# A change to a kernel

A Trainium2 kernel in Tile. Each change is traced through the code before it is run; then its result is given, and at the end why.

## The inputs

From the reference program:

~~~python
kernel_name = 'mk_cond_resid_d2_seqx_r2_5c0246'
~~~

The reference program's inputs, by name, type and shape:

~~~text
x: float32 [64, 128, 512]
cond_1024: float32 [64, 512]
L0_cond_W_f: float32 [512, 512]
L0_cond_b_f: float32 [512]
L0_cond_W_i: float32 [512, 512]
L0_cond_b_i: float32 [512]
L0_cond_W_h: float32 [512, 512]
L0_cond_b_h: float32 [512]
L1_cond_W_z: float32 [512, 512]
L1_cond_U_z: float32 [512, 512]
L1_cond_C_z: float32 [512, 512]
L1_cond_b_z: float32 [512]
L1_cond_W_r: float32 [512, 512]
L1_cond_U_r: float32 [512, 512]
L1_cond_C_r: float32 [512, 512]
L1_cond_b_r: float32 [512]
L1_cond_W: float32 [512, 512]
L1_cond_U: float32 [512, 512]
L1_cond_C: float32 [512, 512]
L1_cond_b: float32 [512]
~~~

## The kernel

This version passes the check below.

~~~python
from contextlib import ExitStack
import concourse.bass as bass
import concourse.tile as tile
from concourse import mybir
from concourse.masks import make_identity
from concourse._compat import with_exitstack
F32 = mybir.dt.float32
AF = mybir.ActivationFunctionType
ALU = mybir.AluOpType
PSUM = bass.MemoryType.PSUM
P = 128
@with_exitstack
def kernel_body(
    ctx: ExitStack,
    tc: tile.TileContext,
    x: bass.AP,
    cond: bass.AP,
    W_f: bass.AP,
    b_f: bass.AP,
    W_i: bass.AP,
    b_i: bass.AP,
    W_h: bass.AP,
    b_h: bass.AP,
    W_z: bass.AP,
    U_z: bass.AP,
    C_z: bass.AP,
    b_z: bass.AP,
    W_r: bass.AP,
    U_r: bass.AP,
    C_r: bass.AP,
    b_r: bass.AP,
    W: bass.AP,
    U: bass.AP,
    C_h: bass.AP,
    b: bass.AP,
    out: bass.AP,
):
    nc = tc.nc
    B, S, D = x.shape
    K = D // P
    GB = 4
    NG = B // GB
    NT = GB * S
    TB = P // GB
    Q = 4
    C = P // Q
    SB = B // 2
    EPS = 1e-8
    const = ctx.enter_context(tc.tile_pool(name="const", bufs=1))
    wpool = ctx.enter_context(tc.tile_pool(name="wpool", bufs=1))
    work = ctx.enter_context(tc.tile_pool(name="work", bufs=2))
    psum = ctx.enter_context(tc.tile_pool(name="psum", bufs=2, space=PSUM))
    ident = const.tile([P, P], F32, name="ident")
    make_identity(nc, ident)
    zeros = const.tile([P, S], F32, name="zeros")
    nc.vector.memset(zeros, 0.0)
    ones = const.tile([1, B], F32, name="ones")
    nc.vector.memset(ones, 1.0)
    x2T = const.tile([P, K, S, B], F32, name="x2T")
    def of_group(g, ks, ts=slice(0, S)):
        return x2T[:, ks, ts, g * GB : (g + 1) * GB]
    def transposed(dst, rows, n=P, m=K):
        tp = psum.tile([P, m, n], F32, tag="tp", name="tp")
        for k in range(m):
            nc.tensor.transpose(tp[:, k, :], rows[:, k * P : (k + 1) * P], ident[:n, :n])
        if len(dst.shape) == 4:
            tp = tp.rearrange("p m (t b) -> p m t b", b=dst.shape[-1])
        nc.scalar.copy(dst, tp)
    W0T = []
    W0 = wpool.tile([P, 3, K, D], F32, tag="wb", name="W0")
    for name, w in (("wf", W_f), ("wi", W_i), ("wh", W_h)):
        t = W0[:, len(W0T)]
        for c in range(K):
            rows = work.tile([P, D], F32, tag="x", bufs=4, name=f"{name}_{c}")
            nc.sync.dma_start(rows, w[c * P : (c + 1) * P, :])
            transposed(t[:, :, c * P : (c + 1) * P], rows)
        W0T.append(t)
    bias0 = work.tile([3 * K, P], F32, tag="f", name="bias0")
    for n, v in enumerate((b_f, b_i, b_h)):
        nc.sync.dma_start(bias0[n * K : (n + 1) * K, :], v.rearrange("(c p) -> c p", p=P))
    biasT = const.tile([P, 1, 3 * K], F32, name="biasT")
    transposed(biasT, bias0, n=3 * K, m=1)
    cond_sb = work.tile([B, D], F32, tag="x", bufs=4, name="cond_sb")
    nc.sync.dma_start(cond_sb, cond)
    condT = const.tile([P, K, B], F32, name="condT")
    transposed(condT, cond_sb, n=B)
    def load_group(g):
        for tb in range(S // TB):
            rows = work.tile([P, D], F32, tag="x", bufs=4, name=f"x_{g}_{tb}")
            nc.sync.dma_start(
                rows,
                x[g * GB : (g + 1) * GB, tb * TB : (tb + 1) * TB, :].rearrange("b t d -> t b d"),
            )
            transposed(of_group(g, slice(0, K), slice(tb * TB, (tb + 1) * TB)), rows)
    def layer0_chunk(g, c):
        ps = []
        for n in range(3):
            p = psum.tile([P, NT], F32, tag=f"p{n}", name=f"p{n}_{g}_{c}")
            for k in range(K):
                nc.tensor.matmul(
                    p,
                    lhsT=W0T[n][:, k, c * P : (c + 1) * P],
                    rhs=of_group(g, k),
                    start=(k == 0),
                    stop=(k == K - 1),
                )
            ps.append(p)
        f = work.tile([P, NT], F32, tag="f", name=f"f_{g}_{c}")
        i = work.tile([P, NT], F32, tag="i", name=f"i_{g}_{c}")
        h = work.tile([P, NT], F32, tag="h", bufs=5, name=f"h_{g}_{c}")
        nc.scalar.activation(f, ps[0], AF.Sigmoid, bias=biasT[:, 0, c : c + 1])
        nc.scalar.activation(i, ps[1], AF.Sigmoid, bias=biasT[:, 0, K + c : K + c + 1])
        nc.vector.scalar_tensor_tensor(h, f, EPS, i, ALU.add, ALU.add)
        nc.vector.reciprocal(h, h)
        nc.gpsimd.tensor_tensor(f, f, h, ALU.mult)
        nc.gpsimd.tensor_tensor(i, i, h, ALU.mult)
        nc.scalar.activation(f, f, AF.Copy, bias=EPS)
        nc.vector.scalar_tensor_tensor(
            i, ps[2], biasT[:, 0, 2 * K + c : 2 * K + c + 1], i, ALU.add, ALU.mult
        )
        fb, ib, hb = (t.rearrange("p (t b) -> p b t", b=GB) for t in (f, i, h))
        for b in range(GB):
            nc.vector.tensor_tensor_scan(
                hb[:, b, ::-1], fb[:, b, ::-1], zeros, 1.0, ALU.mult, ALU.add
            )
        nc.vector.tensor_tensor(i, i, h, ALU.mult)
        for b in range(GB):
            nc.vector.tensor_tensor_scan(hb[:, b, :], ib[:, b, :], zeros, 0.0, ALU.add, ALU.add)
        for b in range(GB):
            n = g * GB + b
            nc.vector.tensor_tensor_scan(
                fb[:, b, :], fb[:, b, :], zeros, condT[:, c, n : n + 1], ALU.mult, ALU.add
            )
        nc.gpsimd.tensor_tensor(h, h, f, ALU.add)
        return h
    GATES = range(3)
    def load_weights(tag, name, ws):
        t = wpool.tile([P, K, 3, D], F32, tag=tag, name=name)
        for n, w in enumerate(ws):
            nc.sync.dma_start(t[:, :, n, :], w.rearrange("(k p) e -> p k e", p=P))
        return t
    def part(w, q):
        return w.rearrange("p g (j q c) -> p g j q c", q=Q, c=C)[:, :, :, q, :]
    def conditioning():
        cw = load_weights("wa", "cw", (C_r, C_z, C_h))
        brows = []
        for n, b_ in enumerate((b_r, b_z, b)):
            brow = work.tile([1, 1, D], F32, tag="x", bufs=4, name=f"brow{n}")
            nc.sync.dma_start(brow, b_.rearrange("(o g e) -> o g e", o=1, g=1))
            brows.append(brow)
        vs = []
        for s in range(2):
            p = psum.tile([P, 3, P], F32, tag="tp", name=f"pv{s}")
            for k in range(K):
                for q in range(Q):
                    nc.tensor.matmul(
                        p[q * SB : (q + 1) * SB],
                        lhsT=condT[:, k, s * SB : (s + 1) * SB],
                        rhs=part(cw[:, k], q),
                        start=(k == 0),
                        stop=False,
                    )
            for n in GATES:
                for q in range(Q):
                    nc.tensor.matmul(
                        p[q * SB : (q + 1) * SB, n],
                        lhsT=ones[:, :SB],
                        rhs=part(brows[n], q),
                        start=False,
                        stop=(n == 2),
                    )
            v = const.tile([P, 3, P], F32, name=f"v{s}")
            nc.scalar.copy(v, p)
            vs.append(v)
        return vs
    load_group(0)
    for g in range(NG):
        if g + 1 < NG:
            load_group(g + 1)
        hidden = []
        for c in range(K):
            hidden.append(layer0_chunk(g, c))
        for c in range(K):
            xc = of_group(g, c)
            nc.gpsimd.tensor_tensor(
                xc, xc, hidden[c].rearrange("p (t b) -> p t b", b=GB), ALU.add
            )
        if g == 0:
            vs = conditioning()
    w_x = load_weights("wa", "w_x", (W_r, W_z, W))
    w_s = load_weights("wb", "w_s", (U_r, U_z, U))
    def pin(instruction):
        return tc.keep_in_program_order(instruction)
    def matmuls(p, lhsT, w, gates, start, stop):
        for k in range(K):
            for q in range(Q):
                pin(
                    nc.tensor.matmul(
                        p[q * SB : (q + 1) * SB, gates],
                        lhsT=lhsT(k),
                        rhs=part(w[:, k, gates], q),
                        start=(start and k == 0),
                        stop=(stop and k == K - 1),
                        skip_group_check=True,
                    )
                )
    RZ, HH = slice(0, 2), slice(2, 3)
    out_parts = out.rearrange("b t (j q c) -> q b t j c", q=Q, c=C)
    out_parts = out.rearrange("b t (j q c) -> q b t j c", q=Q, c=C)
    class Stream:
        def __init__(self, s):
            self.s = s
            self.v = vs[s]
            self.batches = slice(s * SB, (s + 1) * SB)
            self.next_p = None
            self.h = self.hT = None
            self.outs = []
        def x_part(self, t):
            p = psum.tile([P, 3, P], F32, tag=f"p{self.s}", name=f"g{self.s}_{t}")
            matmuls(
                p,
                lambda k: x2T[:, k, t, self.batches],
                w_x,
                slice(0, 3),
                start=True,
                stop=(t == 0),
            )
            self.next_p = p
        def gates(self, t):
            self.p = self.next_p
            tile_ = work.tile([P, 4, P], F32, tag="f", name=f"rz{self.s}_{t}")
            self.rz = tile_[:, 0:2]
            self.rhT = tile_[:, 3]
            rh = tile_[:, 2]
            if t > 0:
                matmuls(
                    self.p,
                    lambda k: self.hT[:, k * SB : (k + 1) * SB],
                    w_s,
                    RZ,
                    start=False,
                    stop=False,
                )
            pin(nc.vector.tensor_tensor(self.rz, self.p[:, RZ], self.v[:, RZ], ALU.add))
            pin(nc.scalar.activation(self.rz, self.rz, AF.Sigmoid))
            if t > 0:
                pin(nc.vector.tensor_tensor(rh, self.rz[:, 0], self.h, ALU.mult))
                pin(nc.vector.transpose(self.rhT, rh))
        def new_state(self, t):
            r, z = self.rz[:, 0], self.rz[:, 1]
            if t > 0:
                pin(nc.gpsimd.tensor_scalar(r, z, -1.0, 1.0, ALU.mult, ALU.add))
                pin(nc.gpsimd.tensor_tensor(r, r, self.h, ALU.mult))
                matmuls(
                    self.p,
                    lambda k: self.rhT[:, k * SB : (k + 1) * SB],
                    w_s,
                    HH,
                    start=False,
                    stop=True,
                )
            tile_ = work.tile([P, 4, P], F32, tag="h", bufs=5, name=f"h{self.s}_{t}")
            h, hh = tile_[:, 0], tile_[:, 3]
            pin(nc.vector.tensor_tensor(hh, self.p[:, 2], self.v[:, 2], ALU.add))
            pin(nc.scalar.activation(hh, hh, AF.Tanh))
            if t > 0:
                pin(nc.vector.tensor_tensor(hh, hh, z, ALU.mult))
                pin(nc.vector.tensor_tensor(h, hh, r, ALU.add))
            else:
                pin(nc.vector.tensor_tensor(h, hh, z, ALU.mult))
            self.h, self.hT, self.oT = h, tile_[:, 1], tile_[:, 2]
            pin(nc.vector.transpose(self.hT, h))
            pin(
                nc.gpsimd.tensor_tensor(
                    self.oT.rearrange("p (k b) -> p k b", k=K),
                    self.hT.rearrange("p (k b) -> p k b", k=K),
                    x2T[:, :, t, self.batches],
                    ALU.add,
                )
            )
        def store(self, t):
            if t % 4 == 0:
                self.o = work.tile([P, 4, P], F32, tag="x", bufs=4, name=f"o{self.s}_{t}")
            pin(nc.vector.transpose(self.o[:, t % 4], self.oT))
            if t % 4 == 3:
                for q in range(Q):
                    nc.sync.dma_start(
                        out_parts[q, self.batches, t - 3 : t + 1],
                        self.o[q * SB : (q + 1) * SB].rearrange("b t (j c) -> b t j c", c=C),
                    )
    streams = [Stream(s) for s in range(2)]
    for st in streams:
        st.x_part(0)
    for t in range(S):
        for st in streams:
            st.gates(t)
            if t > 0:
                st.store(t - 1)
            if t + 1 < S:
                st.x_part(t + 1)
            st.new_state(t)
    for st in streams:
        st.store(S - 1)
_INS = [
    "x", "cond_1024",
    "L0_cond_W_f", "L0_cond_b_f", "L0_cond_W_i", "L0_cond_b_i", "L0_cond_W_h", "L0_cond_b_h",
    "L1_cond_W_z", "L1_cond_U_z", "L1_cond_C_z", "L1_cond_b_z",
    "L1_cond_W_r", "L1_cond_U_r", "L1_cond_C_r", "L1_cond_b_r",
    "L1_cond_W", "L1_cond_U", "L1_cond_C", "L1_cond_b",
]
_OUTS = [((64, 128, 512), "float32")]
def kernel(**inputs):
    import numpy as _np
    import concourse.bacc as _bacc
    import concourse.tile as _tile
    from concourse import mybir as _mybir
    from concourse.bass_utils import run_bass_kernel_spmd as _run
    nc = _bacc.Bacc("TRN2", target_bir_lowering=False, num_devices=1)
    arrays, args = {}, []
    for name in _INS:
        a = _np.ascontiguousarray(inputs[name])
        arrays[f"in_{name}_dram"] = a
        args.append(nc.dram_tensor(f"in_{name}_dram", a.shape, _mybir.dt.from_np(a.dtype), kind="ExternalInput").ap())
    for i, (shape, dtype) in enumerate(_OUTS):
        dt = _mybir.dt.from_np(_np.dtype(dtype))
        args.append(nc.dram_tensor(f"out_{i}_dram", shape, dt, kind="ExternalOutput").ap())
    with _tile.TileContext(nc) as tc:
        kernel_body(tc, *args)
    r = _run(nc, [arrays], core_ids=[0])
    got = tuple(r.results[0][f"out_{i}_dram"] for i in range(len(_OUTS)))
    return got[0]
~~~

## The check

Each version is built for the chip and then run in the instruction-level simulator with its race detector on. The run must end, and the outputs must be finite and agree with the reference within bounds. A version can fail by a data race, a semaphore race, a deadlock, NaN or inf, wrong values, a read of memory that it has not written, or a refusal by the build. The simulator fills memory that was never written with NaN and refuses most reads of bytes that still belong to an earlier tile. Tile gives a tile its slot at its first write; tiles of one tag take their slots in the order in which the code first writes them, while other ready work may be reordered; a deadlock over slots is found when the kernel is built.

## Change 1, to the kernel above

~~~diff
--- before.py
+++ after.py
@@ -42,155 +42,200 @@
     NG = B // GB
     NT = GB * S
     TB = P // GB
+    S1 = S + 1
+    NP = GB * S1 + 1
     Q = 4
     C = P // Q
     SB = B // 2
     EPS = 1e-8
     const = ctx.enter_context(tc.tile_pool(name="const", bufs=1))
     wpool = ctx.enter_context(tc.tile_pool(name="wpool", bufs=1))
-    work = ctx.enter_context(tc.tile_pool(name="work", bufs=2))
+    work = ctx.enter_context(tc.tile_pool(name="work", bufs=1))
     psum = ctx.enter_context(tc.tile_pool(name="psum", bufs=2, space=PSUM))
-    ident = const.tile([P, P], F32, name="ident")
-    make_identity(nc, ident)
-    zeros = const.tile([P, S], F32, name="zeros")
-    nc.vector.memset(zeros, 0.0)
-    ones = const.tile([1, B], F32, name="ones")
-    nc.vector.memset(ones, 1.0)
+    def pin(instruction):
+        return tc.keep_in_program_order(instruction)
     x2T = const.tile([P, K, S, B], F32, name="x2T")
     def of_group(g, ks, ts=slice(0, S)):
         return x2T[:, ks, ts, g * GB : (g + 1) * GB]
-    def transposed(dst, rows, n=P, m=K):
+    w_rows = wpool.tile([P, K, 3, D], F32, tag="wa", name="w_rows")
+    def load_w_rows(c, n):
+        nc.sync.dma_start(w_rows[:, c, n, :], (W_f, W_i, W_h)[n][c * P : (c + 1) * P, :])
+    x_rows = {}
+    def load_x(g, tb, tag="x", bufs=2):
+        rows = work.tile([P, D], F32, tag=tag, bufs=bufs, name=f"x_{g}_{tb}")
+        nc.sync.dma_start(
+            rows,
+            x[g * GB : (g + 1) * GB, tb * TB : (tb + 1) * TB, :].rearrange("b t d -> t b d"),
+        )
+        x_rows[g, tb] = rows
+    load_w_rows(0, 0)
+    for tb in range(K):
+        load_x(0, tb, tag="h", bufs=4)
+    load_w_rows(0, 1)
+    load_w_rows(0, 2)
+    bias0 = const.tile([3 * K, P], F32, name="bias0")
+    for n, v in enumerate((b_f, b_i, b_h)):
+        nc.sync.dma_start(bias0[n * K : (n + 1) * K, :], v.rearrange("(c p) -> c p", p=P))
+    cond_sb = work.tile([B, D], F32, tag="x", bufs=2, name="cond_sb")
+    nc.sync.dma_start(cond_sb, cond)
+    for c in range(1, K):
+        for n in range(3):
+            load_w_rows(c, n)
+    ident = const.tile([P, P], F32, name="ident")
+    make_identity(nc, ident)
+    ones = const.tile([1, SB], F32, name="ones")
+    nc.gpsimd.memset(ones, 1.0)
+    fs = [const.tile([P, NP], F32, name=f"f{n}") for n in range(2)]
+    is_ = [const.tile([P, NP], F32, name=f"i{n}") for n in range(2)]
+    inner = const.tile([P, NP], F32, name="inner")
+    border = const.tile([P, NP], F32, name="border")
+    first = const.tile([P, NP], F32, name="first")
+    for t in (*fs, *is_, border, first):
+        nc.gpsimd.memset(t, 0.0)
+    nc.vector.memset(inner, 1.0)
+    nc.vector.memset(inner[:, 0:NP:S1], 0.0)
+    nc.gpsimd.memset(border[:, 0:NP:S1], 1.0)
+    def by_batch(t):
+        return t[:, 1:NP].rearrange("p (b t) -> p b t", t=S1)[:, :, :S]
+    def transposed(dst, rows, n=P, m=K, copy=nc.scalar.copy):
         tp = psum.tile([P, m, n], F32, tag="tp", name="tp")
         for k in range(m):
-            nc.tensor.transpose(tp[:, k, :], rows[:, k * P : (k + 1) * P], ident[:n, :n])
+            pin(nc.tensor.transpose(tp[:, k, :], rows[:, k * P : (k + 1) * P], ident[:n, :n]))
         if len(dst.shape) == 4:
             tp = tp.rearrange("p m (t b) -> p m t b", b=dst.shape[-1])
-        nc.scalar.copy(dst, tp)
-    W0T = []
-    W0 = wpool.tile([P, 3, K, D], F32, tag="wb", name="W0")
-    for name, w in (("wf", W_f), ("wi", W_i), ("wh", W_h)):
-        t = W0[:, len(W0T)]
-        for c in range(K):
-            rows = work.tile([P, D], F32, tag="x", bufs=4, name=f"{name}_{c}")
-            nc.sync.dma_start(rows, w[c * P : (c + 1) * P, :])
-            transposed(t[:, :, c * P : (c + 1) * P], rows)
-        W0T.append(t)
-    bias0 = work.tile([3 * K, P], F32, tag="f", name="bias0")
-    for n, v in enumerate((b_f, b_i, b_h)):
-        nc.sync.dma_start(bias0[n * K : (n + 1) * K, :], v.rearrange("(c p) -> c p", p=P))
+        pin(copy(dst, tp))
+    W0 = [wpool.tile([P, 3, K, P], F32, tag=f"wb{c}", name=f"W0_{c}") for c in range(K)]
+    def w0_transposed(c, n, copy=nc.scalar.copy):
+        transposed(W0[c][:, n], w_rows[:, c, n, :], copy=copy)
+    def x_transposed(g, tb, copy=nc.scalar.copy):
+        ts = slice(tb * TB, (tb + 1) * TB)
+        transposed(of_group(g, slice(0, K), ts), x_rows.pop((g, tb)), copy=copy)
+    w0_transposed(0, 0)
+    for tb in range(K):
+        x_transposed(0, tb, copy=(nc.vector.tensor_copy, nc.scalar.copy)[tb % 2])
     biasT = const.tile([P, 1, 3 * K], F32, name="biasT")
-    transposed(biasT, bias0, n=3 * K, m=1)
-    cond_sb = work.tile([B, D], F32, tag="x", bufs=4, name="cond_sb")
-    nc.sync.dma_start(cond_sb, cond)
     condT = const.tile([P, K, B], F32, name="condT")
-    transposed(condT, cond_sb, n=B)
-    def load_group(g):
-        for tb in range(S // TB):
-            rows = work.tile([P, D], F32, tag="x", bufs=4, name=f"x_{g}_{tb}")
-            nc.sync.dma_start(
-                rows,
-                x[g * GB : (g + 1) * GB, tb * TB : (tb + 1) * TB, :].rearrange("b t d -> t b d"),
-            )
-            transposed(of_group(g, slice(0, K), slice(tb * TB, (tb + 1) * TB)), rows)
-    def layer0_chunk(g, c):
-        ps = []
-        for n in range(3):
-            p = psum.tile([P, NT], F32, tag=f"p{n}", name=f"p{n}_{g}_{c}")
-            for k in range(K):
+    hidden = {}
+    def gate(g, c, n):
+        p = psum.tile([P, NT], F32, tag=f"p{n}", name=f"p{n}_{g}_{c}")
+        for k in range(K):
+            pin(
                 nc.tensor.matmul(
                     p,
-                    lhsT=W0T[n][:, k, c * P : (c + 1) * P],
+                    lhsT=W0[c][:, n, k, :],
                     rhs=of_group(g, k),
                     start=(k == 0),
                     stop=(k == K - 1),
                 )
-            ps.append(p)
-        f = work.tile([P, NT], F32, tag="f", name=f"f_{g}_{c}")
-        i = work.tile([P, NT], F32, tag="i", name=f"i_{g}_{c}")
-        h = work.tile([P, NT], F32, tag="h", bufs=5, name=f"h_{g}_{c}")
-        nc.scalar.activation(f, ps[0], AF.Sigmoid, bias=biasT[:, 0, c : c + 1])
-        nc.scalar.activation(i, ps[1], AF.Sigmoid, bias=biasT[:, 0, K + c : K + c + 1])
-        nc.vector.scalar_tensor_tensor(h, f, EPS, i, ALU.add, ALU.add)
-        nc.vector.reciprocal(h, h)
-        nc.gpsimd.tensor_tensor(f, f, h, ALU.mult)
-        nc.gpsimd.tensor_tensor(i, i, h, ALU.mult)
-        nc.scalar.activation(f, f, AF.Copy, bias=EPS)
-        nc.vector.scalar_tensor_tensor(
-            i, ps[2], biasT[:, 0, 2 * K + c : 2 * K + c + 1], i, ALU.add, ALU.mult
+            )
+        return p.rearrange("p (t b) -> p b t", b=GB)
+    def add_hidden(g, c):
+        xc = of_group(g, c)
+        h = by_batch(hidden.pop((g, c)))
+        pin(nc.gpsimd.tensor_tensor(xc, xc, h.rearrange("p b t -> p t b"), ALU.add))
+    def chunk_products(g, c):
+        f, i = fs[c % 2], is_[c % 2]
+        fb, ib = by_batch(f), by_batch(i)
+        p = gate(g, c, 0)
+        if g == 0 and c == 0:
+            transposed(biasT, bias0, n=3 * K, m=1)
+        pin(nc.scalar.activation(fb, p, AF.Sigmoid, bias=biasT[:, 0, c : c + 1]))
+        if g == 0 and c == 0:
+            w0_transposed(c, 1)
+        p = gate(g, c, 1)
+        pin(nc.scalar.activation(ib, p, AF.Sigmoid, bias=biasT[:, 0, K + c : K + c + 1]))
+        if g == 0 and c == 0:
+            w0_transposed(c, 2)
+            transposed(condT, cond_sb, n=B)
+        if g == 0 and c + 1 < K:
+            for n in range(3):
+                w0_transposed(c + 1, n)
+        if g + 1 < NG:
+            x_transposed(g + 1, c)
+        return gate(g, c, 2)
+    def chunk_norm(g, c):
+        f, i = fs[c % 2], is_[c % 2]
+        h = work.tile([P, NP], F32, tag="h", bufs=4, name=f"h_{g}_{c}")
+        hidden[g, c] = h
+        pin(nc.vector.scalar_tensor_tensor(h, f, EPS, i, ALU.add, ALU.add))
+        pin(nc.vector.reciprocal(h, h))
+        pin(nc.gpsimd.tensor_tensor(i, i, h, ALU.mult))
+        pin(nc.vector.tensor_tensor(f, f, h, ALU.mult))
+        fb = by_batch(f)
+        pin(nc.scalar.activation(fb, fb, AF.Copy, bias=EPS))
+        pin(
+            nc.gpsimd.tensor_copy(
+                first[:, 0 : NP - 1 : S1], condT[:, c, g * GB : (g + 1) * GB]
+            )
         )
-        fb, ib, hb = (t.rearrange("p (t b) -> p b t", b=GB) for t in (f, i, h))
-        for b in range(GB):
+    def chunk_scaled(g, c, p):
+        f, i, h = fs[c % 2], is_[c % 2], hidden[g, c]
+        bias = biasT[:, 0, 2 * K + c : 2 * K + c + 1]
+        ib = by_batch(i)
+        pin(nc.vector.scalar_tensor_tensor(ib, p, bias, ib, ALU.add, ALU.mult))
+        pin(
             nc.vector.tensor_tensor_scan(
-                hb[:, b, ::-1], fb[:, b, ::-1], zeros, 1.0, ALU.mult, ALU.add
-            )
-        nc.vector.tensor_tensor(i, i, h, ALU.mult)
-        for b in range(GB):
-            nc.vector.tensor_tensor_scan(hb[:, b, :], ib[:, b, :], zeros, 0.0, ALU.add, ALU.add)
-        for b in range(GB):
-            n = g * GB + b
-            nc.vector.tensor_tensor_scan(
-                fb[:, b, :], fb[:, b, :], zeros, condT[:, c, n : n + 1], ALU.mult, ALU.add
-            )
-        nc.gpsimd.tensor_tensor(h, h, f, ALU.add)
-        return h
+                h[:, ::-1], f[:, ::-1], border[:, ::-1], 0.0, ALU.mult, ALU.add
+            )
+        )
+        pin(nc.vector.tensor_tensor(i, i, h, ALU.mult))
+    def chunk_sums(g, c):
+        f, i, h = fs[c % 2], is_[c % 2], hidden[g, c]
+        pin(nc.vector.tensor_tensor_scan(i, inner, i, 0.0, ALU.mult, ALU.add))
+        pin(nc.vector.tensor_tensor_scan(h, f, first, 0.0, ALU.mult, ALU.add))
+    def chunk_hidden(g, c):
+        i, h = is_[c % 2], hidden[g, c]
+        if c == K - 1:
+            for c_ in range(K - 1):
+                add_hidden(g, c_)
+        pin(nc.gpsimd.tensor_tensor(h, i, h, ALU.add))
+        if c == K - 1:
+            add_hidden(g, c)
     GATES = range(3)
-    def load_weights(tag, name, ws):
-        t = wpool.tile([P, K, 3, D], F32, tag=tag, name=name)
+    def load_weights(name, ws):
+        t = wpool.tile([P, K, 3, D], F32, tag="wa", name=name)
         for n, w in enumerate(ws):
             nc.sync.dma_start(t[:, :, n, :], w.rearrange("(k p) e -> p k e", p=P))
         return t
     def part(w, q):
         return w.rearrange("p g (j q c) -> p g j q c", q=Q, c=C)[:, :, :, q, :]
     def conditioning():
-        cw = load_weights("wa", "cw", (C_r, C_z, C_h))
-        brows = []
+        cw = load_weights("cw", (C_r, C_z, C_h))
+        ps = [psum.tile([P, 3, P], F32, tag="tp", name=f"pv{s}") for s in range(2)]
+        for s in range(2):
+            for k in range(K):
+                for q in range(Q):
+                    pin(
+                        nc.tensor.matmul(
+                            ps[s][q * SB : (q + 1) * SB],
+                            lhsT=condT[:, k, s * SB : (s + 1) * SB],
+                            rhs=part(cw[:, k], q),
+                            start=(k == 0),
+                            stop=False,
+                        )
+                    )
         for n, b_ in enumerate((b_r, b_z, b)):
-            brow = work.tile([1, 1, D], F32, tag="x", bufs=4, name=f"brow{n}")
+            brow = work.tile([1, 1, D], F32, tag="x", bufs=2, name=f"brow{n}")
             nc.sync.dma_start(brow, b_.rearrange("(o g e) -> o g e", o=1, g=1))
-            brows.append(brow)
+            for s in range(2):
+                for q in range(Q):
+                    pin(
+                        nc.tensor.matmul(
+                            ps[s][q * SB : (q + 1) * SB, n],
+                            lhsT=ones,
+                            rhs=part(brow, q),
+                            start=False,
+                            stop=(n == 2),
+                        )
+                    )
         vs = []
         for s in range(2):
-            p = psum.tile([P, 3, P], F32, tag="tp", name=f"pv{s}")
-            for k in range(K):
-                for q in range(Q):
-                    nc.tensor.matmul(
-                        p[q * SB : (q + 1) * SB],
-                        lhsT=condT[:, k, s * SB : (s + 1) * SB],
-                        rhs=part(cw[:, k], q),
-                        start=(k == 0),
-                        stop=False,
-                    )
-            for n in GATES:
-                for q in range(Q):
-                    nc.tensor.matmul(
-                        p[q * SB : (q + 1) * SB, n],
-                        lhsT=ones[:, :SB],
-                        rhs=part(brows[n], q),
-                        start=False,
-                        stop=(n == 2),
-                    )
             v = const.tile([P, 3, P], F32, name=f"v{s}")
-            nc.scalar.copy(v, p)
+            pin(nc.scalar.copy(v, ps[s]))
             vs.append(v)
         return vs
-    load_group(0)
-    for g in range(NG):
-        if g + 1 < NG:
-            load_group(g + 1)
-        hidden = []
-        for c in range(K):
-            hidden.append(layer0_chunk(g, c))
-        for c in range(K):
-            xc = of_group(g, c)
-            nc.gpsimd.tensor_tensor(
-                xc, xc, hidden[c].rearrange("p (t b) -> p t b", b=GB), ALU.add
-            )
-        if g == 0:
-            vs = conditioning()
-    w_x = load_weights("wa", "w_x", (W_r, W_z, W))
-    w_s = load_weights("wb", "w_s", (U_r, U_z, U))
-    def pin(instruction):
-        return tc.keep_in_program_order(instruction)
+    RZ, HH = slice(0, 2), slice(2, 3)
+    out_parts = out.rearrange("b t (j q c) -> q b t j c", q=Q, c=C)
     def matmuls(p, lhsT, w, gates, start, stop):
         for k in range(K):
             for q in range(Q):
@@ -198,25 +243,25 @@
                     nc.tensor.matmul(
                         p[q * SB : (q + 1) * SB, gates],
                         lhsT=lhsT(k),
-                        rhs=part(w[:, k, gates], q),
+                        rhs=part(w[k][:, gates], q),
                         start=(start and k == 0),
                         stop=(stop and k == K - 1),
                         skip_group_check=True,
                     )
                 )
-    RZ, HH = slice(0, 2), slice(2, 3)
-    out_parts = out.rearrange("b t (j q c) -> q b t j c", q=Q, c=C)
-    out_parts = out.rearrange("b t (j q c) -> q b t j c", q=Q, c=C)
     class Stream:
         def __init__(self, s):
             self.s = s
             self.v = vs[s]
             self.batches = slice(s * SB, (s + 1) * SB)
-            self.next_p = None
+            self.p = {}
             self.h = self.hT = None
-            self.outs = []
+            self.rz = fs[s][:, : 4 * P].rearrange("p (n e) -> p n e", e=P)
         def x_part(self, t):
+            if t >= S:
+                return
             p = psum.tile([P, 3, P], F32, tag=f"p{self.s}", name=f"g{self.s}_{t}")
+            self.p[t] = p
             matmuls(
                 p,
                 lambda k: x2T[:, k, t, self.batches],
@@ -225,62 +270,50 @@
                 start=True,
                 stop=(t == 0),
             )
-            self.next_p = p
         def gates(self, t):
-            self.p = self.next_p
-            tile_ = work.tile([P, 4, P], F32, tag="f", name=f"rz{self.s}_{t}")
-            self.rz = tile_[:, 0:2]
-            self.rhT = tile_[:, 3]
-            rh = tile_[:, 2]
+            p, rz, rh, rhT = self.p[t], self.rz[:, 0:2], self.rz[:, 2], self.rz[:, 3]
             if t > 0:
+                hT = self.hT
                 matmuls(
-                    self.p,
-                    lambda k: self.hT[:, k * SB : (k + 1) * SB],
-                    w_s,
-                    RZ,
-                    start=False,
-                    stop=False,
-                )
-            pin(nc.vector.tensor_tensor(self.rz, self.p[:, RZ], self.v[:, RZ], ALU.add))
-            pin(nc.scalar.activation(self.rz, self.rz, AF.Sigmoid))
+                    p, lambda k: hT[:, k * SB : (k + 1) * SB], w_s, RZ, start=False, stop=True
+                )
+            pin(nc.vector.tensor_tensor(rz, p[:, RZ], self.v[:, RZ], ALU.add))
+            pin(nc.scalar.activation(rz, rz, AF.Sigmoid))
             if t > 0:
-                pin(nc.vector.tensor_tensor(rh, self.rz[:, 0], self.h, ALU.mult))
-                pin(nc.vector.transpose(self.rhT, rh))
+                pin(nc.vector.tensor_tensor(rh, rz[:, 0], self.h, ALU.mult))
+                pin(nc.vector.transpose(rhT, rh))
         def new_state(self, t):
-            r, z = self.rz[:, 0], self.rz[:, 1]
+            p, r, z, rhT = self.p.pop(t), self.rz[:, 0], self.rz[:, 1], self.rz[:, 3]
             if t > 0:
                 pin(nc.gpsimd.tensor_scalar(r, z, -1.0, 1.0, ALU.mult, ALU.add))
                 pin(nc.gpsimd.tensor_tensor(r, r, self.h, ALU.mult))
                 matmuls(
-                    self.p,
-                    lambda k: self.rhT[:, k * SB : (k + 1) * SB],
-                    w_s,
-                    HH,
-                    start=False,
-                    stop=True,
-                )
-            tile_ = work.tile([P, 4, P], F32, tag="h", bufs=5, name=f"h{self.s}_{t}")
-            h, hh = tile_[:, 0], tile_[:, 3]
-            pin(nc.vector.tensor_tensor(hh, self.p[:, 2], self.v[:, 2], ALU.add))
+                    p, lambda k: rhT[:, k * SB : (k + 1) * SB], w_s, HH, start=False, stop=True
+                )
+            tile_ = work.tile([P, 4, P], F32, tag="h", bufs=4, name=f"h{self.s}_{t}")
+            h, hT, oT, hh = (tile_[:, n] for n in range(4))
+            pin(nc.vector.tensor_tensor(hh, p[:, 2], self.v[:, 2], ALU.add))
             pin(nc.scalar.activation(hh, hh, AF.Tanh))
             if t > 0:
                 pin(nc.vector.tensor_tensor(hh, hh, z, ALU.mult))
                 pin(nc.vector.tensor_tensor(h, hh, r, ALU.add))
             else:
                 pin(nc.vector.tensor_tensor(h, hh, z, ALU.mult))
-            self.h, self.hT, self.oT = h, tile_[:, 1], tile_[:, 2]
-            pin(nc.vector.transpose(self.hT, h))
+            self.h, self.hT, self.oT = h, hT, oT
+            pin(nc.vector.transpose(hT, h))
             pin(
                 nc.gpsimd.tensor_tensor(
-                    self.oT.rearrange("p (k b) -> p k b", k=K),
-                    self.hT.rearrange("p (k b) -> p k b", k=K),
+                    oT.rearrange("p (k b) -> p k b", k=K),
+                    hT.rearrange("p (k b) -> p k b", k=K),
                     x2T[:, :, t, self.batches],
                     ALU.add,
                 )
             )
         def store(self, t):
+            if t < 0:
+                return
             if t % 4 == 0:
-                self.o = work.tile([P, 4, P], F32, tag="x", bufs=4, name=f"o{self.s}_{t}")
+                self.o = work.tile([P, 4, P], F32, tag="x", bufs=2, name=f"o{self.s}_{t}")
             pin(nc.vector.transpose(self.o[:, t % 4], self.oT))
             if t % 4 == 3:
                 for q in range(Q):
@@ -288,19 +321,50 @@
                         out_parts[q, self.batches, t - 3 : t + 1],
                         self.o[q * SB : (q + 1) * SB].rearrange("b t (j c) -> b t j c", c=C),
                     )
-    streams = [Stream(s) for s in range(2)]
-    for st in streams:
-        st.x_part(0)
-    for t in range(S):
-        for st in streams:
-            st.gates(t)
-            if t > 0:
-                st.store(t - 1)
-            if t + 1 < S:
-                st.x_part(t + 1)
-            st.new_state(t)
-    for st in streams:
-        st.store(S - 1)
+        def step(self, t):
+            self.gates(t)
+            self.store(t - 1)
+            self.x_part(t + 1)
+            self.new_state(t)
+    for g in range(NG):
+        for c in range(K):
+            last = g == NG - 1 and c == K - 1
+            if g + 1 < NG:
+                load_x(g + 1, c)
+            p = chunk_products(g, c)
+            chunk_norm(g, c)
+            if last:
+                w_x = [w_x[:, k] for k in range(K)]
+                w_s = []
+                for k in range(K):
+                    w_s.append(wpool.tile([P, 3, D], F32, tag=f"wb{k}", name=f"w_s{k}"))
+                    for n, w in enumerate((U_r, U_z, U)):
+                        nc.sync.dma_start(w_s[k][:, n], w[k * P : (k + 1) * P, :])
+                first_stream = Stream(0)
+                first_stream.x_part(0)
+                first_stream.x_part(1)
+            chunk_scaled(g, c, p)
+            if last:
+                first_stream.gates(0)
+            chunk_sums(g, c)
+            if last:
+                first_stream.new_state(0)
+            chunk_hidden(g, c)
+        if g == 0:
+            vs = conditioning()
+            w_x = load_weights("w_x", (W_r, W_z, W))
+    streams = first_stream, Stream(1)
+    LEAD = 2
+    for t in range(1, S + LEAD):
+        if t < S:
+            streams[0].step(t)
+        if t == LEAD - 1:
+            streams[1].x_part(0)
+        if t >= LEAD:
+            streams[1].step(t - LEAD)
+        if t == S:
+            streams[0].store(S - 1)
+    streams[1].store(S - 1)
 _INS = [
     "x", "cond_1024",
     "L0_cond_W_f", "L0_cond_b_f", "L0_cond_W_i", "L0_cond_b_i", "L0_cond_W_h", "L0_cond_b_h",
~~~

### Trace

1. The diff in order.
 - Constants: S1 = 129, NP = 4*129+1 = 517; `work` default bufs 2 → 1; `pin` moves to the top.
 - Loads: weight rows go to `w_rows` (tag `wa`); x rows of group 0 go to tag `h`, bufs 4; later ones go to tag `x`, bufs 2; `bias0` moves to const.
 - Const tiles: `ones` shrinks to [1, 32]; new `fs`, `is_` (two each), `inner`, `border`, `first`, all [128, 517].
 - `W0` splits into four tiles, tags `wb0..wb3`; transposes are spread over group 0.
 - `layer0_chunk` becomes `chunk_products`, `chunk_norm`, `chunk_scaled`, `chunk_sums`, `chunk_hidden`; four scans become one over bordered rows. Tag `h` goes from 5 to 4 slots.
 - `conditioning`: `pv0`, `pv1` together in tag `tp`; brow in tag `x`.
 - Stream: `rz` lies in `fs[s]`, `p` becomes a dict, gates use `stop=True`, tag `h` bufs 4, tag `x` bufs 2.
 - Main loop: stream 0 starts inside chunk (15, 3); stream 1 trails by LEAD = 2.

2. Space is close, so it is added in bytes per partition, each tile rounded to 32. Const: x2T 4*128*64*4 = 131072; bias0 512; ident 512; ones 128; seven of 2068 → 2080 = 14560; biasT 64; condT 1024; v0, v1 3072. Sum 150944. wpool: wa 24576, wb0..3 4*6144 = 24576, sum 49152. work: h 4*2080 = 8320, x 2*2048 = 4096. Total 212512. The Trainium skill's SBUF page leaves 224 − 16, about 208 KiB; about 212,800 bytes are usable. There are about 300 bytes over. PSUM: tp, p0, p1, p2 with two slots each make 8 banks, exactly all of them.

3. Do the borders of the long scans give the old values? `by_batch` takes 1:517 as (4, 129) and keeps 128, so borders sit at 0, 129, 258, 387, 516. There f and i are memset 0. In `chunk_norm`, h = 1e-8 there, its reciprocal is 1e8, and 0*1e8 = 0, so f and i stay 0 and finite. The `AF.Copy` with EPS touches only `fb`, so border f stays 0. The reverse scan starts at 516: 0*0+1 = 1, then 515 gives f*1, and at 387 it restarts at 1. That is the old initial 1.0. The cumulative scan has `inner` 0 and i 0 at borders, hence restarts at 0. The last scan takes `first` at 0, 129, 258, 387 (four columns, matching condT's four) and restarts at the conditioning value. The values agree with the former per-batch scans, and the border zeros survive to the next chunk of the same parity.

4. Is everything written before it is read in chunk (0, 0)? `w0_transposed(0, 0)` and four `x_transposed(0, tb)` precede gate 0; `biasT` is transposed before the first Sigmoid; `W0[0][:, 1]` before gate 1; `W0[0][:, 2]` and `condT` before gate 2 and the `first` copy. `W0[1]` is filled in chunk 0 before chunk 1. Nothing unwritten is read.

5. Tag `x`, two slots: cond_sb, x_1_0, then x_1_1 takes cond_sb's slot at c = 1, whose transpose ran in chunk 0. x_1_2 takes x_1_0's, transposed in chunk 0 too. The three brows each wait for matmuls traced before them: brow2 follows the reads of brow0. This tag moves forward.

6. Tag `h`, four slots, first trips. x_0_0..x_0_3 take the four. h_0_0 in `chunk_norm(0, 0)` takes x_0_0's slot, whose transposes are earlier on TensorE. h_0_1..h_0_3 do likewise. Now every slot holds a hidden tile, since `hidden.pop` and the last read happen only in `add_hidden`, and that is called only under `if c == K - 1`.
 Middle trip: h_1_0 is first written in `chunk_norm(1, 0)`. It needs h_0_0 released; `add_hidden(0, 0)` stands in `chunk_hidden(0, 3)`, earlier in the program. Groups chain without a stall.

7. Last trip, g = 15, c = 3, `last` true. Order in the code: `chunk_products`, `chunk_norm(15, 3)` (writes h_15_3, the fourth live tile), `x_part(0)`, `x_part(1)`, `chunk_scaled`, `gates(0)`, `chunk_sums`, `new_state(0)`, `chunk_hidden`.
 Does `new_state(0)` find a slot? It does `tile_ = work.tile([P, 4, P], F32, tag="h", bufs=4, name=...)`, first written by `pin(nc.vector.tensor_tensor(hh, p[:, 2], ...))`. Live at that moment: h_15_0, h_15_1, h_15_2 (not yet read by `add_hidden`) and h_15_3 (still to be read by `pin(nc.gpsimd.tensor_tensor(h, i, h, ALU.add))`). All four slots are held. The oldest, h_15_0, is released by `add_hidden(15, 0)`, a GpSimd instruction in `chunk_hidden(15, 3)`, which comes afterwards.

8. Could GpSimd run `add_hidden(15, 0)` early? It is pinned: `pin(nc.gpsimd.tensor_tensor(xc, xc, ...))`. `new_state(0)` also pins a GpSimd instruction, the `oT = hT + x2T` add, standing before it. That add reads `hT`, written by `pin(nc.vector.transpose(hT, h))`, which reads `h`, which comes from `hh`, whose first write waits for the slot. So: hh write waits for release of h_15_0; the release waits for `add_hidden(15, 0)`; that waits in pinned program order behind the oT add; the oT add waits for hT; hT waits for hh. This is a closed cycle. Only `keep_in_program_order` doing nothing would break it; its body is not printed, but its name and use fix same-engine order.

9. Could another slot release it? The four slots are the whole tag; h_15_1 and h_15_2 are released by the same later block, h_15_3 later still. No timing changes this, because slots are fixed counts and the cycle of step 8 is fixed by data and pinned order.

10. Remaining places. Stream 0's `rz` in `fs[0]` against chunk 3's `fs[1]`: parity 3 % 2 = 1, so they are disjoint, and chunk 2's uses of `fs[0]` are earlier. `x_part(0)` reads batches 0..31, groups 0..7, finished long before. `x_part(1)` takes the second p0 slot, whose Sigmoid of chunk (15, 3) or (15, 2) is earlier. w_s tiles in wb0..wb3 wait for gates already traced. Stream 1's `rz` in `fs[1]` starts after `chunk_sums(15, 3)`. `pv0` and `pv1` have separate banks, so their starts do not clear each other's bits. None of these stops the kernel.

11. Weighing: arithmetic, space and order of first reads hold. The one fault is the h slot request of `new_state(0)` placed before `chunk_hidden(15, 3)`, a cycle through four full slots and the pinned GpSimd order, present on every schedule. The forecast is a deadlock over slots, found when the kernel is built.

Verdict before the run: it deadlocks (chance of passing: 4 in 100).

### Result

The version deadlocked.

~~~text
DeadlockException: Deadlock detected!
Tile h0_0_2816 (needed by I-2817, InstTensorTensor from kernel.py::295) is waiting for a slot of tag 'h' of pool 'work' (bufs=4); all of that tag's slots are held by h_15_0_2662, h_15_1_2692, h_15_2_2722, h_15_3_2752.
If the tiles on a line above must be live at the same time, raise bufs= for their tag or give some of them another tag.
  line 391, in kernel: with _tile.TileContext(nc) as tc:
~~~

## Trying a fix

Steps 7 and 8 already found this fault: `h0_0`, first written by the `hh` add of `new_state(0)`, asks for a fifth slot while `h_15_0` to `h_15_3` hold all four. Their releases stand in `chunk_hidden(15, 3)`. It must precede `new_state(0)`; a fifth slot of 2080 bytes exceeds the roughly 300 left.

~~~diff
--- before.py
+++ after.py
@@ -348,7 +348,7 @@
                 first_stream.gates(0)
             chunk_sums(g, c)
+            chunk_hidden(g, c)
             if last:
                 first_stream.new_state(0)
-            chunk_hidden(g, c)
         if g == 0:
             vs = conditioning()
~~~

All four hidden tiles are then read for the last time before `h0_0` is first written, so the pinned GpSimd order frees its slot. No space is added, and `gates(0)` keeps its early place. Afterwards each stream holds at most two `h` tiles, which four slots cover; `o` tiles of the streams alternate within two `x` slots. The remaining risk is a second fault hidden by the early stop: the in-place scans, or values. Chance of passing: 86 in 100.

The patched version passed the check.

The run confirms that the reordered last trip builds and gives right values; the patched version was not run on a chip. The patch cures the fault. It gives up queueing the residual add of `new_state(0)` ahead of the last hidden adds on GpSimd, and keeps `gates(0)` early. "It must precede `new_state(0)`" is too strong: by the printed lines, `add_hidden(15, 0)` placed ahead would free the one slot needed.

## Why change 1 failed

The deciding rule, which the message supplies, is that a fifth live tile of a tag with `bufs=4` waits for a release. The pinned GpSimd order in the code forbids that release. Before the change, tag `h` had `bufs=5` and in the code's order both streams stood after every group's hidden adds. Those adds were not pinned, and none stood behind an instruction that waited for a state tile.

On a chip. The build stops while the instructions are being ordered, so no program exists and nothing reaches a chip.

The trace in hindsight. The forecast was right. Steps 7 and 8 decided it. The message confirms the requester and the four holders; the GpSimd link rests on the code and on the unprinted body of `keep_in_program_order`. The space sum of step 2 recounts to 212512 bytes, about 300 below the usable 212,800 or so, and the patched version, with the same tiles, builds. Its pass also supports the border arithmetic of step 3.

To carry over. When a new consumer is interleaved before the end of an earlier phase that shares its pool tag, count the live tiles at its first write, and check that the last reads which free a slot are not pinned behind instructions that depend on that write.
